# A change to a kernel

A Trainium2 kernel in raw Bass. Each change is traced through the code before it is run; then its result is given, and at the end why.

## The inputs

The reference program's inputs, by name, type and shape:

~~~text
x: float32 [8, 256, 128]
ctx_1024: float32 [8, 256, 128]
mask_BxSxS2_bf1: bool [8, 256, 256]
L0_attn_mem: float32 [64, 128]
L0_attn_wq: float32 [128, 128]
L0_attn_wk: float32 [128, 128]
L0_attn_wv: float32 [128, 128]
L0_attn_wo: float32 [128, 128]
L0_attn_w1: float32 [512, 128]
L0_attn_b1: float32 [512]
L0_attn_w2: float32 [128, 512]
L0_attn_b2: float32 [128]
L0_attn_lin1: float32 [128, 128]
L0_attn_lin2: float32 [128, 128]
L0_attn_alpha: float32 []
L0_attn_theta: float32 []
L0_xattn_wq: float32 [128, 128]
L0_xattn_bq: float32 [128]
L0_xattn_wk: float32 [128, 128]
L0_xattn_bk: float32 [128]
L0_xattn_wv: float32 [128, 128]
L0_xattn_bv: float32 [128]
L0_xattn_wo: float32 [128, 128]
L0_xattn_bo: float32 [128]
L0_ffn_router_w: float32 [8, 128]
L0_ffn_w1: float32 [8, 128, 512]
L0_ffn_w2: float32 [8, 512, 128]
L1_attn_W_Q: float32 [128, 128]
L1_attn_W_K: float32 [128, 128]
L1_attn_W_V: float32 [128, 128]
L1_xattn_igate_w: float32 [8, 384]
L1_xattn_igate_b: float32 [8]
L1_xattn_fgate_w: float32 [8, 384]
L1_xattn_fgate_b: float32 [8]
L1_xattn_out_w: float32 [128]
L1_ffn_gate_w: float32 [8, 128]
L1_ffn_gate_b: float32 [8]
L1_ffn_expert_w: float32 [8, 128, 128]
L1_ffn_expert_b: float32 [8, 128]
~~~

## The kernel

This version passes the check below. Parts that the changes do not touch are left out, as marked.

~~~python
from contextlib import ExitStack
import concourse.bass as bass
from concourse import mybir
F32 = mybir.dt.float32
BF16 = mybir.dt.bfloat16
U8 = mybir.dt.uint8
U32 = mybir.dt.uint32
ALU = mybir.AluOpType
ACT = mybir.ActivationFunctionType
AX = mybir.AxisListType
P = 128
B, S, D = 8, 256, 128
NB = 2
STEPS = B // NB
T = NB * S
NC = T // P
QC = S // P
M = 64
KW = M + S
HID = 512
FC = HID // P
# ... lines 22 to 31 left out
class Signal:
    def __init__(self, sem, per=1, primed=0, extra=0):
        self.sem, self.per, self.primed, self.extra = sem, per, primed, extra
    def count(self, step):
        return self.per + (self.extra if is_first(step) else 0)
    def at(self, step, n=None):
        n = self.count(step) if n is None else n
        return self.sem, self.before(step)[1] + n
    def before(self, step):
        return self.sem, step * self.per + self.primed + (0 if is_first(step) else self.extra)
    def prime(self, eng):
        eng.sem_inc(self.sem, self.primed)
def is_first(step):
    return isinstance(step, int) and step == 0
# ... lines 46 to 66 left out
def decoder_kernel(nc, a, out, parts_dram):
    with ExitStack() as ctx:
        def sb(name, shape, dt=F32, scope=ctx):
            return scope.enter_context(nc.sbuf_tensor(name, shape, dt))
        def signal(name, per=1, primed=0, extra=0):
            return Signal(ctx.enter_context(nc.semaphore(name)), per, primed, extra)
        bank = [ctx.enter_context(nc.psum_tensor(f"bank{i}", [P, 512], F32)) for i in range(8)]
# ... lines 74 to 77 left out
        w1T = sb("w1T", [P, HID])
        w2 = sb("w2", [P, HID])
        w2T = sb("w2T", [P, FC, P])
        w1T_new = sb("w1T_new", [P, HID])
        w2T_new = sb("w2T_new", [P, FC, P])
        b1 = sb("b1", [P, FC])
        b1_new = sb("b1_new", [P, FC])
        b2 = sb("b2", [P, 1])
        b2_new = sb("b2_new", [P, 1])
        rate = sb("rate", [P, 5])
        router = sb("router", [P, E])
        moe_w1 = sb("moe_w1", [P, E, HID])
# ... lines 90 to 94 left out
        gates_w = sb("gates_w", [P, NB, 3, 32 + NB * H2])
# ... lines 96 to 103 left out
        ones = sb("ones", [P, P])
# ... lines 105 to 114 left out
        vT_all = sb("vT_all", [P, STEPS * T])
# ... lines 116 to 120 left out
        zeros_made = signal("zeros_made", 6)
        masks_made = signal("masks_made", 11)
        sums_zero = signal("sums_zero")
        dve_pro = signal("dve_pro", 3)
        xin_loaded = signal("xin_loaded", 16)
        xtok_loaded = signal("xtok_loaded", 16)
        mem_qk = signal("mem_qk")
        mem_q_done = signal("mem_q_done")
        mem_k_done = signal("mem_k_done")
        qk_ready = signal("qk_ready")
        v_ready = signal("v_ready")
        q_copied = signal("q_copied", 1)
        v_copied = signal("v_copied", 6)
        k_copied = signal("k_copied", 2)
        k_copied_too = signal("k_copied_too", 2)
        NU = NB * QC
        scores_a = signal("scores_a", NU, extra=1)
        max_a = signal("max_a", NU, extra=1)
        exp_a = signal("exp_a", NU, extra=1)
        norm_a = signal("norm_a", NU, extra=1)
        pT_a = signal("pT_a", NU, extra=1)
        pTa_copied = signal("pTa_copied", NU, extra=1)
        pTb_copied = signal("pTb_copied", NU, extra=1)
        pv_a = signal("pv_a", NU, extra=1)
        oT_copied = signal("oT_copied", 1, extra=1)
        swa_ready = signal("swa_ready", 1, extra=1)
        vT_copied = signal("vT_copied", 1, extra=1)
        zT_a = signal("zT_a", FC, extra=1)
        z_copied = signal("z_copied", FC)
        hT_a = signal("hT_a", FC, extra=FC)
        pred_a = signal("pred_a", 1)
        e_ready = signal("e_ready", 1)
        eT_tr = signal("eT_tr", 1)
        etok_copied = signal("etok_copied", 1, extra=1)
        zd_ready = signal("zd_ready", NC, extra=1)
# ... lines 156 to 162 stand in the diff
        upd_pe = signal("upd_pe")
        upd_dve = signal("upd_dve")
        updated = signal("updated")
        SR = 2 * DH1 * len(TERMS)
        q_stack = sb("q_stack", [SR, H1 // 2, T], BF16)
        k_stack = sb("k_stack", [SR, H1 // 2, 2, T], BF16)
        v_aug = sb("v_aug", [P, NC, H1, 32])
        neg_max = sb("neg_max", [96, 2, S], BF16)
        seen = sb("seen", [P, E])
        kpad2 = sb("kpad2", [P, H2, T])
        v2_aug = sb("v2_aug", [P, NC, H2, 32])
        ones16 = sb("ones16", [NB * H2, S])
        neg_pm = sb("neg_pm", [96, S], BF16)
        fb_parts = sb("fb_parts", [96, E * P], BF16)
        b_x_loaded = signal("b_x_loaded", 32)
        ctxT_loaded = signal("ctxT_loaded", 16)
        ctx_tok_loaded = signal("ctx_tok_loaded", 16)
        kpad2_loaded = signal("kpad2_loaded", 16 * H2)
        masks_loaded = signal("masks_loaded", 32)
        x_in_used = signal("x_in_used")
        zT_b = signal("zT_b", FC)
        hT_b = signal("hT_b", FC)
        out_mem = signal("out_mem")
        memT_ready = signal("memT_ready")
        lin1 = signal("lin1")
        lin_ready = signal("lin_ready")
        g_ready = signal("g_ready", 2)
        merged = signal("merged")
        merged_tr = signal("merged_tr")
        var_h = signal("var_h")
        rstd_h = signal("rstd_h")
        x_norm_h = signal("x_norm_h", NC)
        x_tr_h = signal("x_tr_h")
        xt_h = signal("xt_h")
        LN = 5
# ... lines 198 to 264 left out
        DEEP = 3
        eu_ready = signal("eu_ready", MU)
        decay_ready = signal("decay_ready", MU)
        c_ready = signal("c_ready", MU)
        pv2_ready = signal("pv2_ready", NB * 2)
        o5_copied = signal("o5_copied", NB)
        o5_tr = signal("o5_tr", NB)
        var2_ready = signal("var2_ready")
        rstd2_ready = signal("rstd2_ready")
        pooled_ready = signal("pooled_ready")
        rep_ready = signal("rep_ready")
        fl_ready = signal("fl_ready")
        fmax_ready = signal("fmax_ready")
        fe_ready = signal("fe_ready")
        f_units = [(2 * cc + c, half) for cc in range(NC // 2) for half in range(2) for c in range(2)]
        FU = len(f_units)
        f_ready = signal("f_ready", FU)
        f_act = signal("f_act", FU, primed=1)
        f_added = signal("f_added", FU // 2)
        out_saved = signal("out_saved", 16, primed=32)
        fb_ready = signal("fb_ready")
        r_zero = signal("r_zero")
        dve_last = signal("dve_last", 4)
        dve_b = signal("dve_b", 119)
        dve_h = signal("dve_h", 5)
        pool_b = signal("pool_b", 2)
        scope_a = ExitStack()
        xin = sb("xin", [P, NB, KW], scope=scope_a)
        xtok = sb("xtok", [P, NC + 1, P], scope=scope_a)
        qT_mem = sb("qT_mem", [P, M], scope=scope_a)
        kpad = sb("kpad", [P, H0, NB, KW], scope=scope_a)
        stats = sb("stats", [P, 2, 16], scope=scope_a)
        oT = sb("oT", [P, T + M], scope=scope_a)
        vT_mem = sb("vT_mem", [P, M], scope=scope_a)
        eT = sb("eT", [P, T + M], scope=scope_a)
# ... lines 300 to 307 stand in the diff
        b1_parts = sb("b1_parts", [96, HID], BF16, scope=scope_a)
        stage = ExitStack()
        qT = sb("qT", [P, T], scope=stage)
        vtok = sb("vtok", [P, NB, 3, P], scope=stage)
        probs = sb("probs", [P, 2, H0, KB], scope=stage)
        probsT_a = sb("probsT_a", [P, 2, H0 * P], scope=stage)
        probsT_b = sb("probsT_b", [WIN, 2, H0 * P], scope=stage)
        stage.close()
        stage = ExitStack()
        th = sb("th", [P, 2, HID], scope=stage)
        ht = sb("ht", [P, 2, HID], scope=stage)
        sl = sb("sl", [P, 2, HID], scope=stage)
        dz = sb("dz", [P, 2, HID], scope=stage)
        stage.close()
        scope_a.close()
        scope_b = ExitStack()
        x_in = sb("x_in", [P, NC, P], scope=scope_b)
        xT_in = sb("xT_in", [P, T], scope=scope_b)
        X = sb("X", [P, NC, P], scope=scope_b)
        XT = sb("XT", [P, T], scope=scope_b)
        Y = sb("Y", [P, NC, P], scope=scope_b)
        R = sb("R", [P, NC, P], scope=scope_b)
        bn = sb("bn", [P, NC, 6], scope=scope_b)
        mv = sb("mv", [P, NC, 2], scope=scope_b)
        deviation = sb("deviation", [P, NC], scope=scope_b)
        rstd = sb("rstd", [P, NC], scope=scope_b)
        ctxT = sb("ctxT", [P, T], scope=scope_b)
        ctx_tok = sb("ctx_tok", [P, NC, P], scope=scope_b)
        mask_q = sb("mask_q", [P, NC, S], U8, scope=scope_b)
        mask_k = sb("mask_k", [P, NC, S], U8, scope=scope_b)
        add_q = sb("add_q", [P, NC, S], scope=scope_b)
        add_k = sb("add_k", [P, NC, S], BF16, scope=scope_b)
        q_parts = sb("q_parts", [P, 3, T], BF16, scope=scope_b)
        k_parts = sb("k_parts", [P, 3, T], BF16, scope=scope_b)
        rec = sb("rec", [P, QC, H1], scope=scope_b)
# ... lines 343 to 380 left out
        stage = ExitStack()
        aq = sb("aq", [P, T], scope=stage)
        ak = sb("ak", [P, T], scope=stage)
        av = sb("av", [P, NC, P], scope=stage)
        ap = sb("ap", [P, NB, 3, P], scope=stage)
        apT = sb("apT", [P, NB, 3 * P], scope=stage)
        ast = sb("ast", [P, 4, NC], scope=stage)
        stage.close()
        stage = ExitStack()
        gi, gf, gl, cs, ga, pm, gm = (hT[0:NB * H2, k, half * S:(half + 1) * S] for k in range(FC) for half in range(2) if (k, half) != (FC - 1, 1))
        pb2 = sb("pb2", [NB * H2, S], BF16, scope=stage)
        a_col = sb("a_col", [P, NC, H2], scope=stage)
        em_col = sb("em_col", [P, NC, H2], scope=stage)
        decay = sb("decay", [P, DEEP, S + P], scope=stage)
        cT = sb("cT", [P, 2, 4, S + P], scope=stage)
        o5 = add_q[:].rearrange("p (b g) s -> p b g s", b=NB)
        den = sb("den", [P, NC, H2], scope=stage)
        hh = o_tok[:].rearrange("p c (h d) -> p c h d", d=DH2)
        hm = sb("hm", [P, 2, NC * H2], scope=stage)
        hrs = sb("hrs", [P, NC * H2], scope=stage)
        gl_act = cT[:].rearrange("p g j s -> p (g j s)")[:, 0:2048].rearrange("p (n f) -> p n f", n=4)
        stage.close()
        stage = ExitStack()
        fb_row = sb("fb_row", [1, 1, E * P], scope=stage)
        fb_m = sb("fb_m", [1, E * P], BF16, scope=stage)
        stage.close()
        scope_b.close()
        block = ctx.enter_context(nc.Block())
        units = [(b, c) for b in range(NB) for c in range(QC)] + [(0, None)]
        def chunks(i):
            return NC + (1 if is_first(i) else 0)
        def s_banks(u):
            return (bank[5], bank[6]) if u % 2 == 0 else (bank[0], bank[2])
        v_banks = (bank[4], bank[7])
        def down_bank(e, c):
# ... lines 416 to 422 stand in the diff
            return ((bank[4], bank[6]), (bank[5], bank[7]), (bank[0], bank[1]))[n % DEEP]
        def k_bank(n):
            return bank[6 + n % 2] if n < 20 else bank[4 + n % 4]
        first_w = [(w[n][:], a[n]) for n in square[:3]] + [
            (xin[:, 0, 0:M], a["L0_attn_memT"]),
            (xin[:, 1, 0:M], a["L0_attn_memT"]),
        ]
        loads_w = [(w[n][:], a[n]) for n in square[3:]] + [
            (w1T[:], a["L0_attn_w1T"]), (w2[:], a["L0_attn_w2"]),
            (w2T[:], a["L0_attn_w2T"].rearrange("(k p) d -> p k d", p=P)),
            (b1[:], a["L0_attn_b1_cols"]),
            (b2[:], a["L0_attn_b2"].unsqueeze(1)),
            (b1_row[:], a["L0_attn_b1"].unsqueeze(0)),
            (rate[:, 0:1], a["L0_attn_alpha"].partition_broadcast(P)),
            (rate[:, 1:2], a["L0_attn_theta"].partition_broadcast(P)),
            (xtok[0:M, NC, :], a["L0_attn_mem"]),
        ]
        late_w = [
            (router[:], a["L0_ffn_router_wT"]),
            (moe_w1[:], a["L0_ffn_w1"].rearrange("e d f -> d e f")),
            (moe_w2[:], a["L0_ffn_w2"].rearrange("e (k p) d -> p e k d", p=P)),
            (x_bq[:], a["L0_xattn_bq"].unsqueeze(1)), (x_bk[:], a["L0_xattn_bk"].unsqueeze(1)),
            (x_bv_rows[:], a["L0_xattn_bv"].partition_broadcast(P)),
            (x_bo_rows[:], a["L0_xattn_bo"].partition_broadcast(P)),
            (out_w_rows[:], a["L1_xattn_out_w"].partition_broadcast(P)),
            (ffn_gw[:], a["L1_ffn_gate_wT"]),
            (ffn_gb_rows[:], a["L1_ffn_gate_b"].partition_broadcast(P)),
            (ffn_w[:], a["L1_ffn_expert_wT"]),
            (ffn_b[:], a["L1_ffn_expert_b"].rearrange("e o -> (e o)").unsqueeze(0)),
        ]
        for row, gate_name in ((0, "igate"), (32, "fgate")):
            for b in range(NB):
                r = slice(row + H2 * b, row + H2 * (b + 1))
                late_w.append((gates_b[r, :], a[f"L1_xattn_{gate_name}_b"].unsqueeze(1)))
                late_w.append((gates_w[:, b, :, r], a[f"L1_xattn_{gate_name}_wT"].rearrange("(j p) e -> p j e", p=P)))
# ... lines 458 to 461 left out
        def _(sp):
# ... lines 463 to 473 left out
            sp.wait_ge(*sums_zero.at(0))
            for dst, src in late_w:
                sp.dma_start(dst, src).then_inc(late_loaded.sem, 16)
            with sp.Fori(0, STEPS - 1) as i:
                sp.wait_ge(*zd_ready.before(i + 1))
                load_xin(i + 1)
                sp.wait_ge(*grads_ready.before(i + 1))
# ... lines 481 to 539 left out
            with sp.Fori(0, STEPS - 1) as i:
                during(i, True)
            during(STEPS - 1, False)
            sp.wait_ge(*out_saved.before(STEPS))
        @block.gpsimd
        def _(pool):
            def select(made, tile, op, fill, base, pattern, channel):
                made.link(pool.affine_select(out=tile, in_=tile, compare_op=op, fill=fill, base=base,
                                             pattern=pattern, channel_multiplier=channel))
            made = Chain(pool, zeros_made, 0)
            made.link(pool.memset(kpad[:], 0.0))
            pool.memset(ident[:], 0.0)
            pool.memset(window[:], 0.0)
            made.link(pool.memset(mem_mask[:], 0.0))
            select(made, ident[:], ALU.not_equal, 1.0, 0, [[-1, P]], 1)
            select(made, mem_mask[:], ALU.is_ge, NEG, 0, [[-1, M]], 1)
            select(made, window[:], ALU.is_gt, NEG, 0, [[1, KB]], -1)
            select(made, window[:], ALU.is_ge, NEG, WIN, [[-1, KB]], 1)
            made.close()
            pool.memset(ones[:], 1.0).then_inc(const_ready.sem, 1)
            pool.memset(future_b[:], 0.0)
            pool.memset(past_b[:], 0.0)
            pool.memset(before_b[:], 1.0)
            pool.memset(head_sel[:], 0.0)
            pool.memset(row_sel[:], 0.0)
            pool.memset(eps[:], EPS)
            pool.iota(iota_e[:], pattern=[[1, E]], base=0, channel_multiplier=0, allow_small_or_imprecise_dtypes=True)
            for t in (b1_parts, q_stack, k_stack, neg_max, neg_pm, kpad2, v_aug, v2_aug, seen, fb_parts):
                pool.memset(t[:], 0.0)
            pool.memset(ones16[:], 1.0)
            made = Chain(pool, masks_made, 0)
            made.link(pool.memset(ones_b[:], 1.0))
            pool.memset(v_aug[:, :, :, DH1:DH1 + 1], 1.0)
            pool.memset(v2_aug[:, :, :, DH2:DH2 + 1], float(DH2) ** -0.5)
            select(made, future_b[:], ALU.is_ge, NEG, 0, [[-1, P]], 1)
            select(made, past_b[:], ALU.is_ge, NEG, 0, [[1, P]], -1)
            select(made, before_b[:], ALU.is_gt, 0.0, 0, [[1, P]], -1)
            for part in range(3):
                rows = slice(32 * part, 32 * part + H1)
                select(made, head_sel[rows], ALU.not_equal, 1.0, 0, [[-1, H1], [0, P]], 1)
# ... lines 580 to 601 stand in the diff
            def k_and_masks(i):
                pool.wait_ge(*kh_ready.at(i))
                pool_chain = Chain(pool, pool_b, i)
                pool_chain.link(pool.tensor_tensor(kr[:], kf[:], k_parts[:, 0, :], ALU.subtract), passed)
                pool_chain.link(pool.tensor_copy(k_parts[:, 1, :], kr[:]))
                pool.tensor_tensor(k_parts[:, 2, :], kr[:], k_parts[:, 1, :], ALU.subtract).then_inc(k_parts_ready.sem, 1)
                wait_apart(pool, passed, *masks_loaded.at(i))
                pool.tensor_scalar(add_q[:], mask_q[:], -1.0, -NEG, ALU.add, ALU.mult)
                pool.tensor_scalar(add_k[:], mask_k[:], -1.0, -NEG, ALU.add, ALU.mult).then_inc(masks_ready.sem, 1)
                pool_chain.close()
            def step(i, following):
                pool.wait_ge(*x_norm.at(i, 2 * NC))
                pool.tensor_tensor(R[:], X[:], X[:], ALU.add).then_inc(x_twice.sem, 1)
                wait_apart(pool, passed, *ctx_tok_loaded.at(i))
                pool.tensor_scalar(v2_aug[:, :, :, 0:DH2], ctx_tok[:].rearrange("p c (h d) -> p c h d", h=H2), float(DH2) ** -0.5, None, ALU.mult).then_inc(v2_ready.sem, 1)
                if following:
                    residual(i + 1)
                    wait_apart(pool, passed, *o5_tr.at(i))
                    k_and_masks(i + 1)
            k_and_masks(0)
            residual(0)
            with pool.Fori(0, STEPS - 1) as i:
                step(i, True)
            step(STEPS - 1, False)
        @block.tensor
        def _(pe):
            pe.wait_ge(first_loaded.sem, 16 * len(first_w))
            pe.matmul(bank[1][:, 0:M], w["L0_attn_wqT"][:], xin[:, 0, 0:M], start=True, stop=True)
            pe.matmul(bank[1][:, M:2 * M], w["L0_attn_wkT"][:], xin[:, 0, 0:M], start=True, stop=True).then_inc(mem_qk.sem, 1)
            pe.wait_ge(*mem_q_done.at(0))
            pe.wait_ge(*mem_k_done.at(0))
            pe.wait_ge(*const_ready.at(0))
            def swa_and_gradients(i):
                nu, last_c = chunks(i), chunks(i) - 1
                pe.wait_ge(*xin_loaded.at(i))
# ... lines 637 to 656 left out
                            last = pe.matmul(dst[:, col:col + KB], qT[:, b * S + c * P:b * S + (c + 1) * P],
                                             kpad[:, h, b, c * P:c * P + KB], start=True, stop=True)
                    last.then_inc(scores_a.sem, 1)
                def transposes(u):
                    b, c = units[u]
                    if u == 0:
                        pe.wait_ge(*v_copied.at(i))
                    else:
                        pe.wait_ge(*pTa_copied.at(i, u))
                        pe.wait_ge(*pTb_copied.at(i, u))
                    wait_apart(pe, passed, *norm_a.at(i, u + 1))
                    s = u % 2
                    for h in range(H0):
                        if c is None:
                            last = pe.transpose(bank[3][0:M, h * P:h * P + M], probs[0:M, s, h, 0:M], ident[0:M, 0:M])
                        else:
                            pe.transpose(bank[3][:, h * P:(h + 1) * P], probs[:, s, h, 0:P], ident[:])
                            last = pe.transpose(bank[4][0:WIN, h * P:(h + 1) * P], probs[:, s, h, P:KB], ident[:])
                    last.then_inc(pT_a.sem, 1)
                def outputs(u):
                    b, c = units[u]
                    s = u % 2
                    pe.wait_ge(*pTb_copied.at(i, u + 1))
                    wait_apart(pe, passed, *pTa_copied.at(i, u + 1))
                    if c is None:
                        pe.wait_ge(*z_copied.at(i))
                    for h in range(H0):
                        r = slice(DH0 * h, DH0 * h + DH0)
                        if c is None:
                            last = pe.matmul(bank[1][r, 0:M], vtok[0:M, 0, 0, r], probsT_a[0:M, s, h * P:h * P + M], start=True, stop=True)
                        else:
                            dst = bank[7][r, (b * QC + c) * P:(b * QC + c + 1) * P]
                            pe.matmul(dst, vtok[:, b, c, r], probsT_a[:, s, h * P:(h + 1) * P], start=True, stop=False)
                            last = pe.matmul(dst, vtok[0:WIN, b, c + 1, r], probsT_b[:, s, h * P:(h + 1) * P], start=False, stop=True)
                    last.then_inc(pv_a.sem, 1)
# ... lines 692 to 698 stand in the diff
                        scores(u + 2)
                    transposes(u)
                    outputs(u)
                    if u == 0:
                        pe.wait_ge(load_w.sem, 16 * len(loads_w))
                    elif u < FC:
                        pe.wait_ge(*z_copied.at(i, u))
                    if u < FC:
                        pe.matmul(bank[1][:], w1T[:, u * P:(u + 1) * P], xin[:, :, M:KW], start=True, stop=True).then_inc(zT_a.sem, 1)
                pe.wait_ge(*max_a.at(i))
                pe.wait_ge(*oT_copied.at(i))
                pe.matmul(bank[0][:], w["L0_attn_woT"][:], oT[:, 0:T], start=True, stop=True).then_inc(swa_ready.sem, 1)
                if is_first(i):
                    pe.matmul(bank[2][:, 0:M], w["L0_attn_woT"][:], oT[:, T:T + M], start=True, stop=True).then_inc(swa_ready.sem, 1)
                    for k in range(FC):
                        last = pe.matmul(bank[1][:, M * (k + 1):M * (k + 2)], w1T[:, k * P:(k + 1) * P], xin[:, 0, 0:M], start=True, stop=True)
                    last.then_inc(zT_a.sem, 1)
                pe.wait_ge(*hT_a.at(i))
                for k in range(FC):
                    last = pe.matmul(bank[3][:], w2T[:, k, :], hT[:, k, 0:T], start=(k == 0), stop=(k == FC - 1))
                if is_first(i):
                    for k in range(FC):
                        last = pe.matmul(bank[4][:, 0:M], w2T[:, k, :], hT[:, k, T:T + M], start=(k == 0), stop=(k == FC - 1))
                last.then_inc(pred_a.sem, 1)
                pe.wait_ge(*e_ready.at(i))
                for c in range(NC):
                    last = pe.transpose(bank[7][:, c * P:(c + 1) * P], eT[:, c * P:(c + 1) * P], ident[:])
                if is_first(i):
                    last = pe.transpose(bank[1][0:M, 0:P], eT[:, T:T + M], ident[:])
                last.then_inc(eT_tr.sem, 1)
                pe.wait_ge(*vT_copied.at(i))
                pe.wait_ge(*etok_copied.at(i))
                def z_and_dh(c):
                    n = P if c < NC else M
# ... lines 733 to 738 stand in the diff
                    pe.matmul(db[0:n], eT[:, c * P:c * P + n], w2[:], start=True, stop=True).then_inc(zd_ready.sem, 1)
                pe.wait_ge(*b1_split.at(0))
                for c in range(3):
                    z_and_dh(c)
                pe.wait_ge(*xtok_loaded.at(i))
                for c in range(last_c + 1):
# ... lines 745 to 750 stand in the diff
            swa_and_gradients(0)
# ... lines 752 to 761 stand in the diff
            pe.wait_ge(*updated.at(0))
            pe.wait_ge(late_loaded.sem, 16 * len(late_w))
            def head(i, n):
                if n == 0:
                    pe.wait_ge(*b_x_loaded.at(i))
                    for k in range(2):
                        pe.matmul(bank[k][:], w1T_new[:, k * P:(k + 1) * P], xT_in[:], start=True, stop=True).then_inc(zT_b.sem, 1)
                if n == 1:
                    for k in range(2, 4):
                        pe.wait_ge(*hT_b.at(i, k - 1))
                        pe.matmul(bank[k - 2][:], w1T_new[:, k * P:(k + 1) * P], xT_in[:], start=True, stop=True).then_inc(zT_b.sem, 1)
                if n == 2:
                    pe.wait_ge(*hT_b.at(i, 3))
                    pe.matmul(bank[0][:], w["L0_attn_lin1T"][:], vT_all[:, bass.ds(i * T, T)], start=True, stop=True).then_inc(lin1.sem, 1)
                    pe.wait_ge(*hT_b.at(i))
                    for k in range(FC):
                        last = pe.matmul(bank[1][:], w2T_new[:, k, :], hT[:, k, 0:T], start=(k == 0), stop=(k == FC - 1))
                    last.then_inc(out_mem.sem, 1)
                if n == 3:
                    pe.wait_ge(*g_ready.at(i, 1))
                    pe.wait_ge(*memT_ready.at(i))
                    pe.matmul(bank[0][:], w["L0_attn_lin2T"][:], memT[:], start=True, stop=True).then_inc(lin_ready.sem, 1)
                if n == 4:
                    pe.wait_ge(*merged.at(i))
                    for c in range(NC):
                        last = pe.transpose(bank[1][:, c * P:(c + 1) * P], g1[:, c * P:(c + 1) * P], ident[:])
                    last.then_inc(merged_tr.sem, 1)
                if n == 5:
                    for c in range(NC):
                        pe.wait_ge(*x_norm_h.at(i, c + 1))
                        last = pe.transpose(bank[0][:, c * P:(c + 1) * P], X1[:, c, :], ident[:])
                    last.then_inc(x_tr_h.sem, 1)
                if n == 6:
                    pe.wait_ge(*xt_h.at(i))
# ... lines 796 to 802 left out
            def step(i, following):
# ... lines 804 to 811 left out
                pe.wait_ge(*f_act.before(i))
# ... lines 813 to 832 left out
                def scores_k(n):
# ... lines 834 to 838 left out
                    elif n < 20:
# ... lines 840 to 976 left out
                def gate_products(j):
                    for b in range(NB):
                        if j == 0:
                            wait_XT(3, b)
                        last = pe.matmul(bank[0][0:32 + NB * H2, 0:S], gates_w[:, b, j, :], (XT if j == 0 else ctxT)[:, b * S:(b + 1) * S],
# ... lines 982 to 1045 left out
                for b in range(NB):
                    for c in range(QC):
                        last = pe.matmul(bank[0][:, b * P:(b + 1) * P], X[:, b * QC + c, :], ones[:], start=(c == 0), stop=(c == QC - 1))
# ... lines 1049 to 1070 left out
            with pe.Fori(0, STEPS - 1) as i:
                step(i, True)
            step(STEPS - 1, False)
        @block.scalar
        def _(act):
# ... lines 1076 to 1078 left out
            def swa_and_gradients(i):
                nu = chunks(i)
# ... lines 1081 to 1099 left out
                for u, (b, c) in enumerate(units[:nu]):
# ... lines 1101 to 1109 left out
                    if u < FC:
                        act.wait_ge(*zT_a.at(i, u + 1))
                        act.activation(hT[:, u, 0:T], bank[1][:], ACT.Identity, bias=b1[:, u:u + 1]).then_inc(z_copied.sem, 1)
                act.wait_ge(*pv_a.at(i))
                act.copy(oT[:, 0:T], bank[7][:]).then_inc(oT_copied.sem, 1)
                if is_first(i):
# ... lines 1116 to 1119 left out
                if is_first(i):
                    act.wait_ge(*zT_a.at(i))
                for k in range(FC if is_first(i) else 0):
                    act.activation(hT[:, k, T:T + M], bank[1][:, M * (k + 1):M * (k + 2)], ACT.Silu, bias=b1[:, k:k + 1]).then_inc(hT_a.sem, 1)
                if is_first(i):
# ... lines 1125 to 1127 left out
                act.copy(etok[:, 0:NC, :], bank[7][:].rearrange("p (c d) -> p c d", c=NC)).then_inc(etok_copied.sem, 1)
                if is_first(i):
                    act.copy(etok[0:M, NC, :], bank[1][0:M, 0:P]).then_inc(etok_copied.sem, 1)
                for c in range(chunks(i)):
                    n, s = (P if c < NC else M), c % 2
                    act.wait_ge(*zd_ready.at(i, c + 1))
                    if c >= 2:
                        act.wait_ge(*dz_ready.at(i, c - 1))
                        act.wait_ge(*grads_ready.at(i, c - 1))
                    act.activation(th[0:n, s], zd_banks(c)[0][0:n], ACT.Tanh, scale=0.5)
                    act.activation(ht[0:n, s], zd_banks(c)[0][0:n], ACT.Silu).then_inc(sg_ready.sem, 1)
            swa_and_gradients(0)
            with act.Fori(0, STEPS - 1) as i:
# ... lines 1141 to 1146 left out
            def head(i, n):
                if n in (0, 1):
                    for k in range(2 * n, 2 * n + 2):
                        act.wait_ge(*zT_b.at(i, k + 1))
                        act.activation(hT[:, k, 0:T], bank[k % 2][:], ACT.Silu, bias=b1_new[:, k:k + 1]).then_inc(hT_b.sem, 1)
# ... lines 1152 to 1236 left out
                    act.wait_ge(*eu_ready.at(i, n + 1))
                    if n >= DEEP:
                        act.wait_ge(*c_ready.at(i, n - DEEP + 1))
                    eb = m_banks(n)[0]
                    act.activation(decay[:, n % DEEP, 0:S], eb[:, 0:S], ACT.Exp, bias=a_col[:, b * QC, h:h + 1])
                    act.activation(decay[:, n % DEEP, S:S + P], eb[:, S:S + P], ACT.Exp, bias=a_col[:, b * QC + 1, h:h + 1]).then_inc(decay_ready.sem, 1)
                    if n == 10:
                        copy_mixed(0)
                copy_mixed(1)
                if following:
                    act.wait_ge(*q_parts_ready.at(i + 1))
                    keys(i + 1)
                act.wait_ge(*var2_ready.at(i))
                act.activation(hrs[:], hm[:, 0, :], ACT.Sqrt, bias=eps[:, 0:1], scale=1.0 / DH2).then_inc(rstd2_ready.sem, 1)
                x_copy(4)
                act.wait_ge(*pooled_ready.at(i))
                act.activation(pooled_rep[:], bank[0][:, 0:NB * P].rearrange("p (b q) -> p b q", b=NB), ACT.Copy, scale=1.0 / S).then_inc(rep_ready.sem, 1)
                act.wait_ge(*fmax_ready.at(i))
                act.activation(fe[:], fl[:], ACT.Exp).then_inc(fe_ready.sem, 1)
                for n in range(FU):
                    act.wait_ge(*f_ready.at(i, n + 1))
                    if n >= 4:
                        act.wait_ge(*f_added.at(i, n // 2 - 1))
                    act.activation(gl_act[:, n % 4], bank[4 + n % 4][:], ACT.Gelu).then_inc(f_act.sem, 1)
            for n in range(HEAD_PARTS):
                if n == 2:
                    act.wait_ge(*k_parts_ready.at(0))
                head(0, n)
                if n == 0:
                    keys(0)
            act.wait_ge(*fb_ready.at(0))
            with act.Fori(0, STEPS - 1) as i:
                step(i, True)
            step(STEPS - 1, False)
# ... lines 1271 to 1277 stand in the diff
            dve.wait_ge(*mem_q_done.at(0))
            for h in range(H0):
                r = slice(DH0 * h, DH0 * h + DH0)
                for b in range(NB):
                    last = dve.tensor_copy(kpad[r, h, b, 0:M], bank[1][r, M:2 * M])
            last.then_inc(mem_k_done.sem, 1)
            dve.wait_ge(*const_ready.at(0))
            def swa_and_gradients(i):
                nu = chunks(i)
                chain = Chain(dve, dve_a, i)
                dve.wait_ge(*qk_ready.at(i))
                for h in range(2):
                    r = slice(DH0 * h, DH0 * h + DH0)
                    dve.tensor_copy(kpad[r, h, :, M:KW], bank[6][r].rearrange("p (b t) -> p b t", b=NB)).then_inc(k_copied.sem, 1)
                def maxima(u):
                    b, c = units[u]
                    n, keys, s = (M, M, u % 2) if c is None else (P, KB, u % 2)
                    if u >= 2:
                        dve.wait_ge(*pT_a.at(i, u - 1))
                    wait_apart(dve, passed, *scores_a.at(i, u + 1))
                    mask = mem_mask if c is None else window
                    for h in range(H0):
                        src = s_banks(u)[h // 2][0:n, (h % 2) * KB:(h % 2) * KB + keys]
                        last = dve.tensor_tensor_reduce(probs[0:n, s, h, 0:keys], src, mask[0:n, 0:keys], 1.0, NEG,
                                                        ALU.add, ALU.max, stats[0:n, s, h:h + 1])
                    chain.link(last)
                    dve.tensor_scalar(stats[0:n, s, 4:8], stats[0:n, s, 0:4], -float(DH0) ** -0.5, None, ALU.mult).then_inc(max_a.sem, 1)
                def normalise(u):
                    n, keys, s = (M, M, u % 2) if units[u][1] is None else (P, KB, u % 2)
                    dve.wait_ge(*exp_a.at(i, u + 1))
                    chain.link(dve.reciprocal(stats[0:n, s, 12:16], stats[0:n, s, 8:12]))
                    dve.tensor_tensor(probs[0:n, s, :, 0:keys], probs[0:n, s, :, 0:keys],
                                      stats[0:n, s, 12:16].unsqueeze(2).to_broadcast([n, H0, keys]), ALU.mult).then_inc(norm_a.sem, 1)
                maxima(0)
                maxima(1)
                normalise(0)
                for u, (b, c) in enumerate(units[:nu]):
                    s = u % 2
                    dve.wait_ge(*pT_a.at(i, u + 1))
                    if c is None:
                        dve.memset(probsT_b[:, s, 0:1], 0.0).then_inc(pTb_copied.sem, 1)
                    else:
                        dve.tensor_copy(probsT_b[:, s], bank[4][0:WIN]).then_inc(pTb_copied.sem, 1)
                    if u + 2 < nu:
                        maxima(u + 2)
                    if u + 1 < nu:
                        normalise(u + 1)
                dve.wait_ge(*swa_ready.at(i, 1))
                dve.tensor_copy(vT_all[:, bass.ds(i * T, T)], bank[0][:]).then_inc(vT_copied.sem, 1)
                dve.wait_ge(*vT_copied.at(i))
                dve.wait_ge(*pred_a.at(i))
                last = dve.scalar_tensor_tensor(eT[:, 0:T], bank[3][:], b2[:, 0:1], vT_all[:, bass.ds(i * T, T)], ALU.add, ALU.subtract)
                if is_first(i):
                    chain.link(dve.scalar_tensor_tensor(eT[:, T:T + M], bank[4][:, 0:M], b2[:, 0:1], vT_mem[:], ALU.add, ALU.subtract))
                    last = dve.tensor_scalar(eT[:, T:T + M], eT[:, T:T + M], float(B), None, ALU.mult)
                last.then_inc(e_ready.sem, 1)
                if is_first(i):
                    dve.wait_ge(load_w.sem, 16 * len(loads_w))
                    dve.wait_ge(*masks_made.at(0))
                    chain.link(dve.tensor_copy(b1_parts[0:1, :], b1_row[:]))
                    chain.link(dve.tensor_tensor(b1_rest[:], b1_row[:], b1_parts[0:1, :], ALU.subtract))
                    chain.link(dve.tensor_copy(b1_mid[:], b1_rest[:]))
                    dve.tensor_copy(b1_parts[32:33, :], b1_mid[:])
                    dve.tensor_tensor(b1_parts[64:65, :], b1_rest[:], b1_mid[:], ALU.subtract).then_inc(b1_split.sem, 1)
                for c in range(chunks(i)):
                    n, s = (P if c < NC else M), c % 2
# ... lines 1344 to 1354 stand in the diff
            swa_and_gradients(0)
            with dve.Fori(0, STEPS - 1) as i:
                swa_and_gradients(i + 1)
            dve.tensor_scalar(rate[:, 2:3], rate[:, 0:1], -1.0, 1.0, ALU.mult, ALU.add)
            dve.tensor_scalar(rate[:, 3:4], rate[:, 1:2], -1.0, None, ALU.mult)
            dve.tensor_scalar(rate[:, 4:5], rate[:, 1:2], -0.5, None, ALU.mult).then_inc(upd_dve.sem, 1)
            dve.wait_ge(upd_dve.sem, 1)
# ... lines 1362 to 1368 stand in the diff
            dve.wait_ge(upd_dve.sem, 2)
            for new, old, grad, step_of in pairs:
                last = dve.scalar_tensor_tensor(new, grad, rate[:, step_of:step_of + 1], new, ALU.mult, ALU.add)
            last.then_inc(updated.sem, 1)
            dve.wait_ge(late_loaded.sem, 16 * len(late_w))
            pro = Chain(dve, dve_pro, 0)
            pro.link(dve.tensor_copy(fb_parts[0:1, :], ffn_b[:]))
            pro.link(dve.tensor_tensor(fb_row[:, 0], ffn_b[:], fb_parts[0:1, :], ALU.subtract))
            pro.link(dve.tensor_copy(fb_m[:], fb_row[:, 0]))
            dve.tensor_copy(fb_parts[32:33, :], fb_m[:])
            dve.tensor_tensor(fb_parts[64:65, :], fb_row[:, 0], fb_m[:], ALU.subtract).then_inc(fb_ready.sem, 1)
            def statistics(chain, x=R, st=bn, m=mv, ready=var_ready, parts=NB, done=None):
                part = [range(p * NC // parts, (p + 1) * NC // parts) for p in range(parts)]
                marks = []
                for p in range(parts):
                    if done:
                        dve.wait_ge(*done[p])
                    for c in part[p]:
                        last = dve.bn_stats(st[:, c, :], x[:, c, :])
                    marks.append(chain.mark(last))
                for p in range(parts):
                    wait_apart(dve, passed, *chain.links.at(chain.step, marks[p]))
                    for c in part[p]:
                        last = dve.bn_aggr(m[:, c, :], st[:, c, :])
                    last.then_inc(ready.sem, 1)
            def normalised(chain, i, n, dst):
                for b in range(NB):
                    dve.wait_ge(*rstd_ready.at(i, n * NB + b + 1))
                    cc = slice(b * QC, (b + 1) * QC)
                    chain.link(dve.reciprocal(rstd[:, cc], deviation[:, cc]))
                    for c in range(b * QC, (b + 1) * QC):
                        dve.tensor_scalar(dst[:, c, :], R[:, c, :], mv[:, c, 0:1], rstd[:, c:c + 1], ALU.subtract, ALU.mult).then_inc(x_norm.sem, 1)
            dve.memset(R[:], 0.0).then_inc(r_zero.sem, 1)
            dve.wait_ge(*r_zero.at(0))
            def head(i, n, chain):
                if n == 2:
# ... lines 1405 to 1407 left out
                    dve.tensor_scalar(memT[:], bank[1][:], b2_new[:, 0:1], None, ALU.add).then_inc(memT_ready.sem, 1)
# ... lines 1409 to 1649 left out
            with dve.Fori(0, STEPS - 1) as i:
                step(i, True)
            step(STEPS - 1, False)
            chain = Chain(dve, dve_last, 0)
            dve.wait_ge(out_saved.sem, 16 * STEPS + 16)
            statistics(chain)
            normalised(chain, STEPS, 0, Y)
# ... lines 1657 to 1690 left out
~~~

## The check

Each version is built for the chip and then run in the instruction-level simulator with its race detector on. The run must end, and the outputs must be finite and agree with the reference within bounds. A version can fail by a data race, a semaphore race, a deadlock, NaN or inf, wrong values, a read of memory that it has not written, or a refusal by the build. The simulator fills memory that was never written with NaN and refuses most reads of bytes that still belong to an earlier tile.

## Change 1, to the kernel above

~~~diff
--- before.py
+++ after.py
@@ -156,7 +156,6 @@
         b1_split = signal("b1_split")
         sg_ready = signal("sg_ready", NC, extra=1)
         dz_ready = signal("dz_ready", NC, extra=1)
-        bias_summed = signal("bias_summed", NC, extra=1)
         grads_ready = signal("grads_ready", NC, extra=1)
         grads_added = signal("grads_added", 1)
         dve_a = signal("dve_a", 2 * NU + 2 * NC, extra=2 + 1 + 2 + 3)
@@ -300,8 +299,7 @@
         etok = sb("etok", [P, NC + 1, P], scope=scope_a)
         grad1 = sb("grad1", [P, HID], scope=scope_a)
         grad2 = sb("grad2", [P, HID], scope=scope_a)
-        dz_sum = sb("dz_sum", [P, HID], scope=scope_a)
-        e_sum = sb("e_sum", [P, P], scope=scope_a)
+        grad_b = sb("grad_b", [P, FC + 1], scope=scope_a)
         b1_row = sb("b1_row", [1, HID], scope=scope_a)
         b1_rest = sb("b1_rest", [1, HID], scope=scope_a)
         b1_mid = sb("b1_mid", [1, HID], BF16, scope=scope_a)
@@ -416,7 +414,7 @@
             return bank[0] if e == E - 1 and c >= QC else bank[2 + e % 2]
         HEAD_PARTS = 7
         def zd_banks(c):
-            return ((bank[5], bank[6]), (bank[4], bank[2]), (bank[7], bank[1]))[c % 3]
+            return (bank[5], bank[4])[c % 2], (bank[6], bank[2], bank[7])[c % 3]
         def q_bank(n):
             return bank[4 + n % 4] if n < 12 else (bank[4], bank[5], bank[2])[n % 3]
         def m_banks(n):
@@ -580,22 +578,6 @@
                 select(made, row_sel[32 * part:32 * part + 1], ALU.not_equal, 1.0, 0, [[0, P]], 1)
             made.link(pool.tensor_copy(ident_b[:], ident[:]))
             made.close()
-            pool.wait_ge(*sums_zero.at(0))
-            def sums(i):
-                for c in range(chunks(i)):
-                    n, s = (P if c < NC else M), c % 2
-                    pool.wait_ge(*dz_ready.at(i, c + 1))
-                    if c == 0:
-                        pool.wait_ge(*etok_copied.at(i))
-                    if c > 0:
-                        pool.wait_ge(*bias_summed.at(i, c))
-                    elif not is_first(i):
-                        pool.wait_ge(*bias_summed.before(i))
-                    pool.tensor_tensor(e_sum[0:n], e_sum[0:n], etok[0:n, c, :], ALU.add)
-                    pool.tensor_tensor(dz_sum[0:n], dz_sum[0:n], dz[0:n, s], ALU.add).then_inc(bias_summed.sem, 1)
-            sums(0)
-            with pool.Fori(0, STEPS - 1) as i:
-                sums(i + 1)
             def residual(i):
                 pool.wait_ge(*x_norm_h.at(i))
                 pool.tensor_tensor(R1[:], X1, x_bo_rows[:].unsqueeze(1).to_broadcast([P, NC, P]), ALU.add).then_inc(x_plus.sem, 1)
@@ -692,7 +674,6 @@
                 scores(0)
                 if not is_first(i):
                     pe.wait_ge(*grads_added.before(i))
-                    pe.wait_ge(*bias_summed.before(i))
                 scores(1)
                 for u in range(nu):
                     if u + 2 < nu:
@@ -733,6 +714,8 @@
                     zb, db = zd_banks(c)
                     if c >= 3:
                         pe.wait_ge(*dz_ready.at(i, c - 2))
+                    if c >= 2:
+                        pe.wait_ge(*sg_ready.at(i, c - 1))
                     x_c = xin[:, c // QC, M + (c % QC) * P:M + (c % QC + 1) * P] if c < NC else xin[:, 0, 0:M]
                     pe.matmul(zb[0:n], x_c, w1T[:], start=True, stop=False)
                     pe.matmul(zb[0:n], row_sel[:, 0:n], b1_parts[:], start=False, stop=True)
@@ -745,6 +728,10 @@
                     n, s = (P if c < NC else M), c % 2
                     pe.wait_ge(*dz_ready.at(i, c + 1))
                     pe.matmul(bank[0][:], xtok[0:n, c, :], dz[0:n, s], start=(c == 0), stop=(c == last_c))
+                    for k in range(FC):
+                        pe.matmul(bank[1][:, k:k + 1], dz[0:n, s, k * P:(k + 1) * P], ones[0:n, 0:1],
+                                  start=(c == 0 and k == 0), stop=(c == last_c), skip_group_check=True)
+                    pe.matmul(bank[1][:, FC:FC + 1], etok[0:n, c, :], ones[0:n, 0:1], start=False, stop=(c == last_c), skip_group_check=True)
                     pe.matmul(bank[3][:], etok[0:n, c, :], ht[0:n, s], start=(c == 0), stop=(c == last_c)).then_inc(grads_ready.sem, 1)
                     if c + 3 <= last_c:
                         z_and_dh(c + 3)
@@ -752,10 +739,6 @@
             with pe.Fori(0, STEPS - 1) as i:
                 swa_and_gradients(i + 1)
             pe.wait_ge(*grads_added.before(STEPS))
-            pe.wait_ge(*bias_summed.before(STEPS))
-            for k in range(FC):
-                pe.matmul(bank[1][:, k:k + 1], dz_sum[:, k * P:(k + 1) * P], ones[:, 0:1], start=True, stop=True)
-            pe.matmul(bank[1][:, FC:FC + 1], e_sum[:], ones[:, 0:1], start=True, stop=True)
             for k in range(FC):
                 last = pe.transpose(bank[4][:, k * P:(k + 1) * P], grad2[:, k * P:(k + 1) * P], ident[:])
             last.then_inc(upd_pe.sem, 1)
@@ -1271,7 +1254,7 @@
             roots(STEPS, 0)
         @block.vector
         def _(dve):
-            for t in (gates_w, dz_sum, e_sum, grad1, grad2):
+            for t in (gates_w, grad_b, grad1, grad2):
                 last = dve.memset(t[:], 0.0)
             last.then_inc(sums_zero.sem, 1)
             dve.wait_ge(*zeros_made.at(0, 1))
@@ -1344,11 +1327,11 @@
                     dve.wait_ge(*sg_ready.at(i, c + 1))
                     if c >= 2:
                         dve.wait_ge(*grads_ready.at(i, c - 1))
-                        dve.wait_ge(*bias_summed.at(i, c - 1))
                     chain.link(dve.scalar_tensor_tensor(sl[0:n, s], ht[0:n, s], -1.0, th[0:n, s], ALU.add, ALU.mult))
                     chain.link(dve.tensor_tensor(sl[0:n, s], ht[0:n, s], sl[0:n, s], ALU.subtract))
                     dve.scalar_tensor_tensor(dz[0:n, s], sl[0:n, s], 1.0, zd_banks(c)[1][0:n], ALU.add, ALU.mult).then_inc(dz_ready.sem, 1)
                 dve.wait_ge(*grads_ready.at(i))
+                dve.tensor_tensor(grad_b[:], grad_b[:], bank[1][:, 0:FC + 1], ALU.add)
                 dve.tensor_tensor(grad1[:], grad1[:], bank[0][:], ALU.add)
                 dve.tensor_tensor(grad2[:], grad2[:], bank[3][:], ALU.add).then_inc(grads_added.sem, 1)
                 chain.close()
@@ -1362,7 +1345,7 @@
             dve.wait_ge(*upd_pe.at(0))
             pairs = [(w1T_new[:], w1T[:], grad1[:], 4),
                      (w2T_new[:].rearrange("p k d -> p (k d)"), w2T[:].rearrange("p k d -> p (k d)"), bank[4][:], 3),
-                     (b1_new[:], b1[:], bank[1][:, 0:FC], 4), (b2_new[:], b2[:], bank[1][:, FC:FC + 1], 3)]
+                     (b1_new[:], b1[:], grad_b[:, 0:FC], 4), (b2_new[:], b2[:], grad_b[:, FC:FC + 1], 3)]
             for new, old, grad, step_of in pairs:
                 last = dve.tensor_scalar(new, old, rate[:, 2:3], None, ALU.mult)
             last.then_inc(upd_dve.sem, 1)
~~~

### Trace

**Step 1. Hunks in order.**
- Signals: `bias_summed` goes.
- SBUF: `dz_sum` (2048 B) and `e_sum` (512 B) go, and `grad_b` [P, 5] (20 B) arrives in `scope_a`.
- `zd_banks`: zb alternates 5, 4; db cycles 6, 2, 7. Bank 1 leaves the pair.
- GpSimd: the `sums` loop goes, with its waits on `sums_zero`, `dz_ready`, `etok_copied` and `bias_summed`.
- PE: the `bias_summed.before(i)` wait goes after `scores(0)`.
- PE: `z_and_dh` gains a `sg_ready.at(i, c - 1)` wait for c >= 2.
- PE: five N=1 matmuls per chunk into columns 0..4 of bank 1.
- PE: the final bias matmuls and their wait go.
- DVE: the memset list names `grad_b`; a `bias_summed` wait goes; `grad_b` gains an add from bank 1; `pairs` reads `grad_b`.

**Step 2. Rotation of the z and dh banks.** NC = 512/128 = 4, so step 0 has 5 chunks and the others 4. (zb, db) for c = 0..4: (5,6), (4,2), (5,7), (4,6), (5,2). Is each bank drained before reuse?
- c=2 rewrites bank 5; it waits for `sg_ready` 1. ACT increments that on its second read of zb(0).
- c=3 rewrites 4 and 6; it waits for `dz_ready` 1 (DVE has read bank 6) and `sg_ready` 2 (ACT has read bank 4).
- c=4 rewrites 5 and 2; it waits for `dz_ready` 2 and `sg_ready` 3.

Every reuse has its reader's count in front of it.

**Step 3. Can the new wait close a cycle?** z(2) is issued before the gradient loop and needs ACT chunk 0, which needs only `zd_ready` 1, already issued. z(3) follows gradients of chunk 0 and needs `sg_ready` 2; ACT chunk 1 needs only `zd_ready` 2. z(4) follows gradients of chunk 1 and needs `sg_ready` 3. ACT chunk 2 needs `zd_ready` 3, `dz_ready` 1 and `grads_ready` 1, all earlier on PE's path. There is no cycle. Across steps `sg_ready.at` gives 1..5 for step 0 and then 5 + n, which agrees with NC and `extra=1`.

**Step 4. What those banks held on entry to the chunks.** Bank 7 holds the error transposes; ACT's `act.copy(etok[:, 0:NC, :], bank[7]...)` is covered by `pe.wait_ge(*etok_copied.at(i))`. Bank 4 held the memory prediction, read by DVE before `e_ready`, which PE waits for. Bank 2 held the memory output of step 0; its reader is in lines left out, but `vT_copied` counts one extra for step 0, and PE waits for the full count.

**Step 5. Bank 1 as an accumulator.** Who else uses it? ACT reads the 64x128 memory transpose from it before the second `etok_copied`, and PE waits for both. The earlier z reads precede `hT_a`, also awaited. `zd_banks` no longer names it, so nothing starts a group there between chunk 0 and the last chunk.

Do the flags give five separate sums? The only start is `start=(c == 0 and k == 0)`. Its output spans 128 partitions, and the Trainium skill's PSUM page says such a start clears the written bits of the whole 2 KiB bank on every quadrant written. At c=0, columns 1..3 and column 4 therefore meet clear bits and overwrite; column 0 overwrites by its start. From c=1 on all five add. The columns are disjoint, the arrangement that page allows. Stale z values in bank 1 are overwritten. `skip_group_check=True` is on all five.

**Step 6. Operands and values.** `dz[0:n, s, k*P:(k+1)*P]` is [n,128] and `ones[0:n, 0:1]` is [n,1], giving [128,1]: column k, partition p is the token sum of dz at k*128+p, the layout `b1` has. For c=4, n = 64 and only written rows are contracted. `etok[0:n, c, :]` gives column 4. Who wrote `ones`? GpSimd's memset increments `const_ready`, which PE waits for at its start. `etok` was written before `etok_copied`. The old sums covered the same chunks, so the result is the same up to rounding.

**Step 7. Lifetime of dz and etok without GpSimd.** DVE overwrites dz slot c%2 for c >= 2 after `grads_ready.at(i, c - 1)`. The increment sits on the bank 3 matmul, after the bias matmuls of that chunk, and TensorE matmuls complete in program order by the Trainium skill's TensorE page. The same holds for etok, rewritten after a later `eT_tr`. The stage buffers over dz (qT, vtok, probs) are refilled after PE products of the next step, later in PE's order.

**Step 8. Reading bank 1 on DVE.** `dve.wait_ge(*grads_ready.at(i))` precedes the add, so PE has finished. The add has one PSUM input and one SBUF input, which is legal. Does PE rewrite bank 1 too soon? The next printed writer is the z product at u=0, behind `pe.wait_ge(*grads_added.before(i))`; that increment is on the grad2 add, third on a FIFO queue, so the bank 1 read is finished. `scores(0)` uses banks 5 and 6. Lines 637 to 656 hold the q, k and v products ahead of that wait; their banks are partly unseen. K is printed in bank 6 and `v_banks` is 4 and 7. The bank of Q is not printed: a remaining uncertainty, not a finding.

**Step 9. grad_b through the steps.** It is zeroed in the opening memset loop. Each add reads the previous step's value; in between, DVE waits on PE work that itself followed `grads_added`, so the write has landed. At the end PE waits for `grads_added.before(STEPS)` = 4, then transposes into bank 4 and raises `upd_pe`; DVE waits for that before `pairs` reads `grad_b`. Columns 0..3 feed b1 at rate 4 and column 4 feeds b2 at rate 3, as before. Bank 4's last z was drained before its dz.

**Step 10. Moved addresses.** The total of `scope_a` shrinks. `grad_b` stands where `dz_sum` stood, about 27264 B into `scope_a`. In `scope_b` the loaded tensors x_in through mask_k end near 18.6 KB, so an early load there would not reach it; q_parts (about 24.7 to 27.8 KB) does, but computation fills it after the update.

**Step 11. GpSimd with the loop gone.** After `made.close()` it proceeds to `k_and_masks(0)`, held by `kh_ready.at(0)`. Its producer is in lines left out; it belongs to the second phase, whose printed PE work stands behind `updated`. `sums_zero` still has its waiter on the sync queue, and no printed line names `bias_summed` any more.

**Step 12. Weighing.** No printed line yields a fault. The riskiest new access is DVE's read of bank 1 against the next step's first write there; `pe.wait_ge(*grads_added.before(i))` closes it for every printed writer. The unseen Q bank is the remaining doubt, and would give a race if it were bank 1. The forecast is a pass.

Verdict before the run: it passes the check (chance of passing: 85 in 100).

### Result

The version passed the check. It also gave the right result on a Trainium2 chip.

## Why change 1 passed

A near version failed with a data race:

~~~text
PsumBankConflict: PSUM bank conflict (core 0): PE WRITE(bank4) and the earlier Activation READ(bank4) both use PSUM bank 4, partitions 0-31, and nothing orders them: the earlier instruction is Activation instruction #56 and engine PE is only synchronized with Activation instructions through #54.
Prior Instruction I-3194 : ACT Activation out=[dt.float32@ht_set+512:[[1024, 128], [1, 512]]] in=[dt.float32@bank4_set:[[512, 128], [1, 512]], 0, 1, 0] func=ActivationFunctionType.Silu  update:S[sg_ready]++1
[cut]
~~~

From that version to this one:

~~~diff
--- before.py
+++ after.py
@@ -715,6 +715,6 @@
                     if c >= 3:
                         pe.wait_ge(*dz_ready.at(i, c - 2))
-                    elif c == 2:
-                        pe.wait_ge(*sg_ready.at(i, 1))
+                    if c >= 2:
+                        pe.wait_ge(*sg_ready.at(i, c - 1))
                     x_c = xin[:, c // QC, M + (c % QC) * P:M + (c % QC + 1) * P] if c < NC else xin[:, 0, 0:M]
                     pe.matmul(zb[0:n], x_c, w1T[:], start=True, stop=False)
~~~

The new `zd_banks` is where this could most easily have broken. `(bank[5], bank[4])[c % 2]` returns a z bank to PE after two chunks, while `dz_ready.at(i, c - 2)` covers ACT only through chunk c-3.

For c=3, z goes back into bank 4. That bank was read by ACT's Tanh and Silu for chunk 1, which end with `sg_ready` 2. `dz_ready` 1 proves only `sg_ready` 1. The line that keeps it right is `pe.wait_ge(*sg_ready.at(i, c - 1))` under `if c >= 2`: it asks for 1, 2, 3 at c = 2, 3, 4.

The near version had that wait only in `elif c == 2`. Its message shows PE writing bank 4 against a Silu into `ht_set+512`, slot 1, with PE synchronized through #54 of #56. This fits chunk 0's Silu as #54 and chunk 1's Silu as #56. Bank 5 at c=4 would likely have been exposed the same way (not run).

In the old three-pair rotation `dz_ready.at(i, c - 2)` was enough, because a z bank returned after three chunks. The rule is in the message (nothing orders the pair) and in the Trainium skill's PSUM page: two engines in one bank and quadrant at once collide.

The trace in hindsight. The forecast was right. Step 2 decided it: its counts for bank 4 at c=3 and bank 5 at c=4 recount correctly, and they are what the near version lacked.

Step 7 is false in "The stage buffers over dz (qT, vtok, probs)". dz lies at bytes 12288 to 16384 of its stage, while qT and vtok end at 5120 and probs by 11264. probsT_a and probsT_b overlap dz. The refill of probsT_b waits for `pT_a`; that of probsT_a is in lines left out, but it takes the transposes that `pT_a` announces, so the conclusion stands.

Step 3's "5 + n" is the count for step 1 alone; a later step i gives 4i + 1 + n, and the agreement it claims still holds.

Step 12 ranked the bank 1 read as riskiest; the near run points to the z banks.

Steps 4 (bank 2's reader), 8 (Q's bank), 10 and 11 (what precedes `kh_ready`) rested on left-out lines. The pass shows no fault there in the simulator, and the chip run gave the right result.

To carry over. When a PSUM rotation is shortened, recount for each reuse which engine last read the bank, and check that the writer's wait covers that engine's chunk and not merely an earlier one implied by another semaphore.
